# A change to a kernel

A Trainium2 kernel in raw Bass. Each change is traced through the code before it is run; then its result is given, and at the end why.

## The inputs

From the reference program:

~~~python
kernel_name = 'mk_decoder_postln_d1_seqx_r4_3c1b0a'
~~~

The reference program's inputs, by name, type and shape:

~~~text
x: float32 [16, 256, 256]
ctx_1024: float32 [16, 256, 256]
L0_attn_Wq: float32 [256, 256]
L0_attn_bq: float32 [256]
L0_attn_Wk: float32 [256, 256]
L0_attn_bk: float32 [256]
L0_attn_Wv: float32 [256, 256]
L0_attn_bv: float32 [256]
L0_attn_Wo: float32 [256, 256]
L0_attn_bo: float32 [256]
L0_xattn_in_proj_w: float32 [768, 256]
L0_xattn_in_proj_b: float32 [768]
L0_xattn_out_proj_w: float32 [256, 256]
L0_xattn_out_proj_b: float32 [256]
L0_ffn_router_weight: float32 [32, 256]
L0_ffn_router_bias: float32 [32]
L0_ffn_gate_w: float32 [32, 128, 256]
L0_ffn_up_w: float32 [32, 128, 256]
L0_ffn_down_w: float32 [32, 256, 128]
L0_ffn_shared_gate_w: float32 [256, 256]
L0_ffn_shared_up_w: float32 [256, 256]
L0_ffn_shared_down_w: float32 [256, 256]
~~~

## The kernel

This version passes the check below. Parts that the changes do not touch are left out, as marked.

~~~python
import numpy as np
import concourse.bass as bass
from concourse import mybir
from contextlib import ExitStack
import functools
P = 128
D = 256
DK = D // P
S = 256
T = S // P
H, HD = 16, 16
CH = 64
NP = H // 2
E, EI = 32, 128
GRP, GE = 4, E // 4
TOPK, TOPG = 4, 2
# ... lines 17 to 20 left out
RW = D + 2
UNROLL = 8
ROWS = 16
YS = 4
# ... lines 25 to 31 stand in the diff
    "a_v", "a_vo", "a_x1", "a_x1T", "a_x2", "a_x2T", "a_xbT", "a_z", "g_frs", "g_iota", "g_pow1", "g_pow2", "g_rs1",
    "g_rs2", "g_xc", "g_xc2", "ld_cT", "ld_const", "ld_hs", "ld_qk", "ld_vo", "ld_w", "ld_wq", "ld_we", "ld_x", "ld_xT",
    "p_av1", "p_av2", "p_den", "p_down", "p_gu", "p_hbT", "p_k", "p_out2", "p_pTa", "p_pTb", "p_prT", "p_q", "p_rank",
    "p_router", "p_s1", "p_s2", "p_setup", "p_sg", "p_spread", "p_su", "p_sum", "p_tab", "p_vo", "p_x1T", "p_x2T",
    "p_xbT", "p_z", "st_hs", "st_zrow", "v_adr", "v_fve", "v_h1", "v_hb", "v_hb1", "v_hs", "v_key", "v_msel",
    "v_mx", "v_mxa", "v_mxb", "v_nblk", "v_nmr", "v_o", "v_onehot", "v_own", "v_place", "v_r", "v_rden", "v_rep", "v_route",
    "v_setup", "v_sha", "v_shb", "v_sum", "v_tab", "v_ve1", "v_ve2", "v_yb", "v_zrow",
# ... lines 39 to 41 left out
def quarters(rows, full):
    tails = range(E + 1)
    most = 0
    for n4 in tails:
        for n3 in range(E + 1 - n4):
            for n2 in range(E + 1 - n4 - n3):
                for n1 in range(E + 1 - n4 - n3 - n2):
                    least = n1 + (QR + 1) * n2 + (2 * QR + 1) * n3 + (3 * QR + 1) * n4
                    least += (rows - least) % P
                    if least <= min(rows, QR * n1 + 2 * QR * n2 + 3 * QR * n3 + (P - 1) * n4):
                        spare = full - (rows - least) // P
# ... lines 53 to 61 left out
def slots(nseq):
    _, _, full, groups = shapes(nseq)
    every = full // groups
    out = []
    for g in range(groups):
        out += [("F", g * every + j) for j in range(every)] + [("Q", g)]
    return out + [("F", j) for j in range(groups * every, full)]
def constants(nseq):
    n, region, full, groups = shapes(nseq)
    p = np.arange(P)
    row = lambda *a: np.tile(np.concatenate(a), (P, 1))
    parts = [
        np.eye(P),
        (p[:, None] < p[None, :]),
        np.ones((P, P)),
        (p[:, None] // HD % 2 == np.arange(2)[None]),
        np.concatenate([((np.arange(62)[None] - 30) % 16 // 2 == 0) & (np.arange(62)[None] >= 30) &
                        (p[:, None] // CH == (a + np.arange(62)[None]) % 2) for a in range(2)], axis=1),
        np.concatenate([p[:, None] == 32 * q + np.arange(D)[None] // HD for q in range(4)], axis=1),
        np.tile(np.arange(E) * region + P + 1.0, (P, 1)),
        (p[:, None] <= np.arange(E)[None]),
        row(np.arange(full), np.arange(4 * groups)),
# ... lines 84 to 86 left out
        row([0, P - 1, QR - 1]),
        n * TOPK + np.arange(full + groups)[None, :] * P + p[:, None],
    ]
    at, out = 0, {}
    for name, a in zip(("ident", "before", "ones", "headmask", "denmask", "spread", "region", "upto", "number",
                        "part", "part32", "minus", "round", "nowhere"), parts):
        out[name] = (at, a.shape[1])
        at += a.shape[1]
    return out, np.concatenate([a.astype(np.float32) for a in parts], axis=1)
def build(nc, d, out):
    F32, I32 = mybir.dt.float32, mybir.dt.int32
    ALU, ACT, AX = mybir.AluOpType, mybir.ActivationFunctionType, mybir.AxisListType
    nseq = d["x"].shape[0]
    N, REGION, FULL, GROUPS = shapes(nseq)
    CC, _ = constants(nseq)
    TABLE = CC["number"][1]
    SLOTS = slots(nseq)
    BLOCKS = len(SLOTS)
    TILES = N // P
    routed = nc.dram_tensor("routed", (E * REGION, RW), F32).ap()
# ... lines 107 to 109 left out
    with ctx:
# ... lines 111 to 115 left out
        bank = [banks[:, b, :] for b in range(8)]
        const = sb("const", [P, sum(w for _, w in CC.values())])
        def c(name, rows=P):
            at, w = CC[name]
            return const[0:rows, at:at + w]
        ident = c("ident")
        b_attn = sb("b_attn", [P, DK, 4])
        b_cross = sb("b_cross", [P, DK, 2])
# ... lines 124 to 136 stand in the diff
        g_vo = sb("g_vo", [P, DK, D + 1])
        g_bias = sb("g_bias", [P, DK, 2])
        bk_masked = sb("bk_masked", [P, DK, 2])
        c_bqbk = sb("c_bqbk", [P, 1])
        c_out = sb("c_out", [P, 2, D])
        counts = sb("counts", [E, 1])
        cnt_i = sb("cnt_i", [E, 3], I32)
# ... lines 144 to 147 left out
        zrow = sb("zrow", [P, RW])
        dest_id = sb("dest_id", [P, TOPK, T], I32)
# ... lines 150 to 155 left out
        def late(at, n):
            return w_flat[:, (nseq - LATE) * SHARE + at:(nseq - LATE) * SHARE + at + n]
# ... lines 158 to 165 left out
        t12 = late(0, 1024).rearrange("p (j t s) -> p j t s", j=2, t=T)
# ... lines 167 to 203 left out
        row = [sa(f"row{u}", [P, TOPK, T, RW]) for u in range(2)]
# ... lines 205 to 222 left out
        idx = [sa(f"idx{u}", [P, T, TOPK], I32) for u in range(2)]
# ... lines 224 to 234 left out
        tab_i = sb("tab_i", [1, 2, TABLE], I32)
        onehot = sb("onehot", [E, TABLE])
        away = sb("away", [P, BLOCKS], I32)
        rowsb = [sb(f"rowsb{u}", [P, RW]) for u in range(ROWS)]
        idcol = [sb(f"idcol{u}", [P, 1], I32) for u in range(ROWS)]
# ... lines 240 to 248 left out
        f4 = [w_flat[:, u * TOPK * FT * D:(u + 1) * TOPK * FT * D].rearrange("p (k t d) -> p k t d", k=TOPK, t=FT)
# ... lines 250 to 255 left out
        SEM = {name: sem(name) for name in SEMAPHORES}
# ... lines 257 to 266 left out
        def values(engine, row, n):
            _, v = nc.values_load_multi_w_load_instructions(
                tab_i[0:1, row, n:n + UNROLL], engines=[engine], min_val=0,
                max_val=(E * REGION - (P if n < FULL else QR), (E - 1) * 3 * D)[row],
                skip_runtime_bounds_check_because="the table is clamped to the experts and their regions for any counts")
            return {n + u: v[u] for u in range(UNROLL)}
        def quarter(g):
            return range(FULL + 4 * g, FULL + 4 * g + 4)
        def loads(s):
            return sum(64 if SLOTS[a][0] == "Q" else 16 for a in range(s % ROWS, s + 1, ROWS))
        blk = ctx.enter_context(nc.Block())
        def live(i):
            return 0 <= i < nseq
# ... lines 280 to 295 stand in the diff
                e.matmul(bank[2][:, 0:1], rep[:, k, 0, :], b_attn[:, k, 1:2], start=k == 0, stop=k == DK - 1)
# ... lines 297 to 310 stand in the diff
        def pe_z(e, i):
            e.wait_ge(SEM["ld_xT"], 16 * (i + 1))
            after(e, SEM["v_key"], i - 4)
            for db in range(DK):
                for k in range(DK):
                    m = e.matmul(bank[5][:, db * S:(db + 1) * S], g_qk[:, k, db * P:(db + 1) * P], xT[:, k, :],
                                 start=k == 0, stop=k == DK - 1)
            m.then_inc(SEM["p_z"], 1)
        def pe_vo(e, i):
            after(e, SEM["a_v"], i)
            after(e, SEM["v_ve2"], i - 2)
            for t in range(T):
                for k in range(DK):
                    m = e.matmul(bank[(6, 4)[t]][:, 0:D + 1], xT[:, k, t * P:(t + 1) * P],
                                 g_vo[:, k, :], start=k == 0, stop=k == DK - 1)
# ... lines 326 to 351 left out
        def pe_k(e, i):
            for db in range(DK):
                for k in range(DK):
                    m = e.matmul(bank[1][:, db * S:(db + 1) * S], w_cross[:, k, 1, db * P:(db + 1) * P],
                                 cT[:, k, :, 0:2, :], start=k == 0, stop=k == DK - 1)
            m.then_inc(SEM["p_k"], 1)
        def pe_v(e, i):
            e.wait_ge(SEM["ld_cT"], 16 * (i + 1))
            after(e, SEM["a_vo"], min(i + 1, nseq))
            for t in range(T):
                for h in range(2):
                    for k in range(DK):
                        m = e.matmul(bank[4][:, t * D + h * P:t * D + (h + 1) * P],
                                     cT[:, k, t, h:h + 2, :].rearrange("p a c -> p (a c)"),
                                     w_cross[:, k, 2, :].rearrange("p (n h d) -> p n h d", h=2, d=HD)[:, :, h, :],
                                     start=k == 0, stop=k == DK - 1)
        def pe_q(e, i):
            e.wait_ge(SEM["a_x1T"], i + 1)
            for db in range(DK):
                for k in range(DK):
                    m = e.matmul(bank[0][:, db * S:(db + 1) * S], w_cross[:, k, 0, db * P:(db + 1) * P], x1T[:, k, :],
                                 start=k == 0, stop=k == DK - 1)
            m.then_inc(SEM["p_q"], 1)
        def pe_scores2(e, i):
            e.wait_ge(SEM["a_q"], i + 1)
            after(e, SEM["v_ve1"], min(i + 2, nseq))
            for t in range(T):
                for hf in range(DK):
                    for a in range(2):
                        for j in range(4):
                            ch, rows = 2 * t + a, slice(32 * j, 32 * j + 32)
                            at = (t * DK + hf) * 2 * CH
# ... lines 384 to 414 left out
        def pe_av2(e, i):
# ... lines 416 to 418 left out
            for t in range(T):
                for g in range(DK):
                    for a in range(2):
                        at = slice(g * S + t * P + a * CH, g * S + t * P + (a + 1) * CH)
# ... lines 423 to 426 left out
        def pe_spread(e, i):
            e.wait_ge(SEM["v_rden"], i + 1)
            for t in range(T):
                for a in range(2):
                    for g in range(DK):
                        at = slice(g * S + t * P + a * CH, g * S + t * P + (a + 1) * CH)
# ... lines 433 to 481 left out
        def pe_tables(e):
# ... lines 483 to 493 left out
            e.matmul(bank[5][0:1, TABLE:2 * TABLE - FULL], rows_full[:, :], onehot[:, FULL:TABLE], start=True, stop=True)
            e.matmul(bank[6][0:1, 0:TABLE], c("ones", E)[:, 0:1], past[:, :], start=True, stop=True)
            e.matmul(bank[6][0:1, TABLE:TABLE + FULL], nblk[:, 0:1], past[:, 0:FULL], start=True, stop=True)
            e.matmul(bank[6][0:1, TABLE + FULL:2 * TABLE], nblk[:, 1:2], past[:, FULL:TABLE], start=True, stop=True)\
                .then_inc(SEM["p_tab"], 1)
            e.wait_ge(SEM["v_adr"], 1)
            e.matmul(bank[7][:, 0:FULL], c("ones", 1), tab[:, 3, 0:FULL], start=True, stop=True)
            for q in range(4):
                m = e.matmul(bank[7][q * QR:(q + 1) * QR, FULL:FULL + GROUPS], c("ones", 1)[:, 0:QR],
                             tab[:, 3, FULL + q:TABLE:4], start=True, stop=True)
# ... lines 504 to 509 left out
        def pe_gu(e, s):
            e.wait_ge(SEM["a_xbT"], s + 1)
            kind, g = SLOTS[s]
# ... lines 513 to 516 left out
                                 xbT[s % 2][:, k * P:(k + 1) * P], start=k == 0, stop=k == DK - 1)
            if kind == "Q":
                e.wait_ge(SEM["ld_wq"], 64 * (g + 1))
            for k in range(DK if kind == "Q" else 0):
# ... lines 521 to 527 stand in the diff
            transpose(e, bank[2 + s % 4][:, 2 * EI:2 * EI + P], hb[s % 4][:, :]).then_inc(SEM["p_hbT"], 1)
        def pe_down(e, s, w):
            kind, g = SLOTS[s]
            o = bank[6 + s % 2]
            if kind == "F":
                e.wait_ge(SEM["v_hb"], s + 1)
                m = e.matmul(o[:, 0:D], hb[s % 4][:, :], w_flat[:, bass.ds(w.pop(g) + 2 * D, D)], start=True, stop=True)
            else:
# ... lines 536 to 542 stand in the diff
            return a.rearrange("p t d -> p (t d)")
        def part(g, k):
            return flat(f4[g % STEPS][:, k, 0:OUTS[g][1], :])
        def sum_rows(g):
            return bank[g % 8][:, 0:OUTS[g][1] * D]
        def sync_out(e):
            for a in range(YS):
                e.wait_ge(SEM[f"st_y{a}"], 16 * ((BLOCKS - 1 - a) // YS + 1))
            for g, (j, n) in enumerate(OUTS):
# ... lines 552 to 556 left out
        def pe_out(e):
# ... lines 558 to 572 left out
            for g in range(len(OUTS)):
# ... lines 574 to 577 left out
                for k in range(2):
                    m = e.matmul(sum_rows(g), ident, part(g, k), start=False, stop=k == 1)
                m.then_inc(SEM["p_sum"], 1)
        def vec_out(e, ch):
            def sums(g):
                u, n = g % STEPS, OUTS[g][1]
                e.wait_ge(SEM[f"ld_f{u}"], 16 * (g // STEPS + 1))
                ch(e.tensor_tensor(part(g, 3), part(g, 2), part(g, 3), ALU.add))
                e.wait_ge(SEM["p_sum"], g + 1)
                e.tensor_tensor(part(g, 3), sum_rows(g), part(g, 3), ALU.add).then_inc(SEM["v_sum"], 1)
# ... lines 588 to 594 left out
                e.tensor_scalar(fve[u][:, 0:n], fag[u][:, 0:n, 1], TOPK * TOPK * LN_EPS, None, ALU.add).then_inc(SEM["v_fve"], 1)
            def means(g):
                u, n = g % STEPS, OUTS[g][1]
                e.wait_ge(SEM["g_frs"], g + 1)
                e.scalar_tensor_tensor(fnmr[u][:, 0:n], fag[u][:, 0:n, 0], -1.0, frs[u][:, 0:n], ALU.mult, ALU.mult)\
# ... lines 600 to 605 left out
        def pool_out(e):
            for g, (j, n) in enumerate(OUTS):
# ... lines 608 to 610 left out
        def act_out(e):
            for g, (j, n) in enumerate(OUTS):
# ... lines 613 to 624 left out
        def _(e):
            pe_setup(e)
            e.wait_ge(SEM["v_setup"], 1)
            for t in range(nseq + 6):
# ... lines 629 to 631 left out
                    pe_x2T(e, t - 4)
                if live(t):
                    pe_z(e, t)
                if live(t - 4):
# ... lines 636 to 642 stand in the diff
                    if t == 0:
                        pe_setup_out(e)
                if live(t - 5):
                    pe_up(e, t - 5)
# ... lines 647 to 657 left out
                    pe_k(e, t)
                if live(t):
                    pe_prT(e, t)
                if live(t - 2):
# ... lines 662 to 668 stand in the diff
                if live(t - 2):
                    pe_spread(e, t - 2)
                if live(t - 1):
                    pe_q(e, t - 1)
# ... lines 673 to 678 left out
            e.wait_ge(SEM["v_tab"], 1)
# ... lines 680 to 685 left out
            for s in range(BLOCKS):
                if s + 3 < BLOCKS:
                    kind, n = SLOTS[s + 3]
# ... lines 689 to 693 left out
                if s + 1 < BLOCKS and SLOTS[s + 1][0] == "Q":
# ... lines 695 to 699 left out
        def act_z(e, i):
            e.wait_ge(SEM["p_z"], i + 1)
            for k in range(DK):
                m = e.activation(zT[:, k, :], bank[5][:, k * S:(k + 1) * S], ACT.Identity, bias=g_bias[:, k, 0:1])
            m.then_inc(SEM["a_z"], 1)
        def act_k(e, i):
            for k in range(DK):
                for hh in range(2):
                    places = slice(0, 4, 3) if hh == 0 else slice(1, 3)
                    m = e.activation(
                        kM[i % 2][:, k, :, :, :].rearrange("p (t a) h c -> p t (a h) c", a=2)[:, :, places, :],
                        bank[1][:, k * S:(k + 1) * S].rearrange("p (t a c) -> p t a c", a=2, c=CH),
                        ACT.Identity, scale=c("headmask")[:, hh:hh + 1], bias=bk_masked[:, k, hh:hh + 1])
        def act_v(e, i):
            for t in range(T):
                for hh in range(2):
                    for a in range(2):
                        rows = slice((a ^ hh) * CH, ((a ^ hh) + 1) * CH)
                        at = (2 * a + hh) * HD
                        m = e.activation(vM[i % 2][rows, t, :, at:at + HD],
                                         bank[4][rows, t * D + hh * P:t * D + (hh + 1) * P].rearrange("p (n d) -> p n d", d=HD),
# ... lines 721 to 728 left out
        def act_tanh(e, i):
            e.wait_ge(SEM["p_s1"], i + 1)
            for t in range(T):
                e.activation(t12[:, 0, t, :], bank[5][:, t * S:(t + 1) * S], ACT.Tanh, scale=0.5, bias=r_half[i % 2][:, t:t + 1])
                m = e.activation(t12[:, 1, t, :], bank[5][:, t * S:(t + 1) * S], ACT.Tanh, bias=r_sb[i % 2][:, t:t + 1])
# ... lines 734 to 749 left out
        def act_q(e, i):
            e.wait_ge(SEM["p_q"], i + 1)
            for k in range(DK):
                m = e.activation(qT[:, k, :], bank[0][:, k * S:(k + 1) * S], ACT.Identity, bias=b_cross[:, k, 0:1])
# ... lines 754 to 777 left out
        def act_row(e, i):
            after(e, SEM[f"st_rowa{i % 2}"], 16 * TOPK * (i // 2))
            after(e, SEM[f"st_rowb{i % 2}"], 16 * TOPK * (i // 2))
            e.activation(row[i % 2][:, :, :, 0:D],
                         x2[i % 2][:, :, :].rearrange("p (k t) d -> p k t d", k=1).to_broadcast([P, TOPK, T, D]), ACT.Copy)\
# ... lines 783 to 789 left out
        def act_sc(e, i):
            e.wait_ge(SEM["p_router"], i + 1)
            e.activation(sc[:, :, :].rearrange("p a b -> p (a b)"), bank[7][:, 0:T * E], ACT.Tanh, scale=0.5)\
                .then_inc(SEM["a_sc"], 1)
        def act_gates(e, i):
            e.wait_ge(SEM["p_sg"], i + 1)
            after(e, SEM["st_hs"], 16 * (i - 1))
            e.activation(hs[i % 2][:, :, :].rearrange("p a b -> p (a b)"), bank[6][:, :], ACT.Tanh, scale=0.5)\
# ... lines 798 to 801 left out
        def act_gb(e, s):
            e.wait_ge(SEM["p_gu"], s + 1)
            e.activation(gb[s % 4][:, :], bank[2 + s % 4][:, 0:EI], ACT.Tanh, scale=0.5).then_inc(SEM["a_gb"], 1)
        def act_hbT(e, s):
            g = SLOTS[s][1]
            e.wait_ge(SEM["p_hbT"], g + 1)
            copy(e, hbT[g % 2][:, :], bank[2 + s % 4][:, 2 * EI:2 * EI + P], "a_hbT")
        def act_wgu(e, s, w):
            kind, n = SLOTS[s]
            if kind == "F":
                if n % UNROLL == 0:
                    w.update(values(mybir.EngineType.Activation, 1, n))
# ... lines 814 to 820 stand in the diff
                if live(t):
                    act_z(e, t)
                if live(t - 4):
# ... lines 824 to 858 left out
            e.wait_ge(SEM["v_tab"], 1)
# ... lines 860 to 870 left out
            for s in range(BLOCKS):
# ... lines 872 to 875 left out
                if s + 1 < BLOCKS and SLOTS[s + 1][0] == "Q":
# ... lines 877 to 880 left out
        def vec_r(e, i, ch):
            e.wait_ge(SEM["p_vo"], i + 1)
            for t in range(T):
                m = e.tensor_scalar(r_sb[i % 2][:, t:t + 1], bank[(6, 4)[t]][:, D:D + 1],
                                    c_bqbk[:, 0:1], None, ALU.add)
            ch(m)
            e.tensor_scalar(r_half[i % 2][:, :], r_sb[i % 2][:, :], 0.5, None, ALU.mult)
            e.tensor_scalar(r_neg[i % 2][:, :], r_sb[i % 2][:, :], -1.0, None, ALU.mult).then_inc(SEM["v_r"], 1)
        def vec_th(e, i, ch):
# ... lines 890 to 898 left out
            e.tensor_tensor(nmx[:, :], mx[:, :], tenth_neg[:, :], ALU.mult).then_inc(SEM["v_mx"], 1)
        def stats(e, ch, stats, aggr, neg, ve, told, src):
# ... lines 901 to 907 left out
            e.tensor_scalar(ve[:, :], aggr[:, :, 1], LN_EPS, None, ALU.add).then_inc(SEM[told], 1)
# ... lines 909 to 939 left out
        def vec_o(e, i, ch):
# ... lines 941 to 943 left out
            e.tensor_tensor(f, bank[3][:, :], f, ALU.mult).then_inc(SEM["v_o"], 1)
# ... lines 945 to 995 left out
        def vec_hs1(e, i, ch):
            e.wait_ge(SEM["a_hg"], i + 1)
            f = hs[i % 2][:, :, :].rearrange("p a b -> p (a b)")
            e.scalar_tensor_tensor(f, f, 1.0, bank[6][:, :], ALU.add, ALU.mult).then_inc(SEM["v_h1"], 1)
        def vec_hs2(e, i, ch):
            e.wait_ge(SEM["p_su"], i + 1)
            f = hs[i % 2][:, :, :].rearrange("p a b -> p (a b)")
            e.scalar_tensor_tensor(f, f, 0.5 * TOPK, bank[7][:, :], ALU.mult, ALU.mult).then_inc(SEM["v_hs"], 1)
        def vec_key(e, i, ch):
# ... lines 1005 to 1026 left out
            e.tensor_reduce(row[i % 2][:, :, :, D].rearrange("p k t -> p t k"), mine[:, :, :, :], AX.X, ALU.add)\
                .then_inc(SEM["v_key"], 1)
        def vec_tables(e, ch):
            full, tails = slice(0, FULL), slice(FULL, TABLE)
            e.memset(step[:, full], float(P))
            e.memset(step[:, tails], float(QR))
            e.wait_ge(SEM["p_tab"], 1)
            ch(e.tensor_copy(counts[:, :], bank[7][0:E, 0:1]))
            ch(e.tensor_scalar(cnt_i[:, :], c("round", E), counts[:, 0:1], None, ALU.add))
# ... lines 1036 to 1038 left out
            ch(e.scalar_tensor_tensor(over[:, :], place[:, E:E + 1], -4.0, place[:, E + 2:E + 3], ALU.mult, ALU.add))
            ch(e.scalar_tensor_tensor(order[:, :], over[:, :], 64.0, c("minus", E), ALU.mult, ALU.add))
            e.tensor_scalar(place[:, 0:E], ident[0:E, 0:E], order[:, 0:1], None, ALU.mult).then_inc(SEM["v_place"], 1)
            e.tensor_scalar(rows_full[:, :], place[:, E:E + 1], float(P), None, ALU.mult)
            e.wait_ge(SEM["p_tab"], 2)
            ch(e.tensor_scalar(above[:, :], bank[7][0:E, 8:8 + E], order[:, 0:1], None, ALU.is_gt))
            ch(e.tensor_reduce(rank[:, :], above[:, :], AX.X, ALU.add))
            ch(e.tensor_tensor(rank[:, :], bank[7][0:E, 8 + E:9 + E], rank[:, :], ALU.add))
            ch(e.scalar_tensor_tensor(nblk[:, 1:2], rank[:, :], float(FULL), over[:, :], ALU.is_ge, ALU.mult))
# ... lines 1048 to 1059 left out
            e.tensor_scalar(tab[:, 1, :], bank[6][0:1, 0:TABLE], float(E - 1), None, ALU.min)
            ch(e.tensor_tensor(tab[:, 0, :], c("number", 1), bank[6][0:1, TABLE:2 * TABLE], ALU.subtract))
            e.tensor_tensor(tab[:, 2, :], bank[5][0:1, 0:TABLE], step[:, :], ALU.subtract)
            ch(e.tensor_tensor(tab[:, 0, :], tab[:, 0, :], step[:, :], ALU.mult))
            ch(e.tensor_tensor(tab[:, 0, tails], bank[5][0:1, TABLE:2 * TABLE - FULL], tab[:, 0, tails], ALU.add))
            e.tensor_tensor(tab[:, 3, :], tab[:, 0, :], tab[:, 2, :], ALU.subtract)
            ch(e.tensor_tensor(tab[:, 0, :], tab[:, 0, :], tab[:, 2, :], ALU.min))
            ch(e.scalar_tensor_tensor(tab[:, 0, :], tab[:, 1, :], float(REGION), tab[:, 0, :], ALU.mult, ALU.add))
            e.tensor_scalar(tab_i[:, 0, :], tab[:, 0, :], float(P), None, ALU.add).then_inc(SEM["v_adr"], 1)
            e.tensor_scalar(tab_i[:, 1, :], tab[:, 1, :], float(3 * D), None, ALU.mult).then_inc(SEM["v_tab"], 1)
            e.wait_ge(SEM["p_tab"], 5)
            e.scalar_tensor_tensor(away[:, full], bank[7][:, full], c("part")[:, 0:1], c("nowhere")[:, full],
                                   ALU.is_gt, ALU.mult)
            ch(e.scalar_tensor_tensor(away[:, FULL:], bank[7][:, FULL:FULL + GROUPS], c("part32")[:, 0:1],
                                      c("nowhere")[:, FULL:], ALU.is_gt, ALU.mult))
        def vec_hb(e, s):
            e.wait_ge(SEM["a_gb"], s + 1)
            e.scalar_tensor_tensor(hb1[s % 2][:, :], gb[s % 4][:, :], 1.0, bank[2 + s % 4][:, 0:EI],
                                   ALU.add, ALU.mult).then_inc(SEM["v_hb1"], 1)
            e.wait_ge(SEM["v_hb1"], s + 1)
            e.tensor_tensor(hb[s % 4][:, :], hb1[s % 2][:, :], bank[2 + s % 4][:, EI:2 * EI], ALU.mult)\
                .then_inc(SEM["v_hb"], 1)
        def vec_idx(e, s):
            kind, n = SLOTS[s]
            at = n if kind == "F" else FULL + n
            e.wait_ge(SEM[f"ld_row{s % ROWS}"], loads(s))
            e.tensor_tensor(idcol[s % ROWS][:, :], rowsb[s % ROWS][:, D + 1:RW].bitcast(I32), away[:, at:at + 1],
                            ALU.max)
        def vec_yb(e, s):
            e.wait_ge(SEM["p_down"], s + 1)
            after(e, SEM[f"st_y{s % YS}"], 16 * (s // YS))
            e.scalar_tensor_tensor(yb[s % YS][:, :], bank[6 + s % 2][:, 0:D], rowsb[s % ROWS][:, D:D + 1],
                                   rowsb[s % ROWS][:, 0:D], ALU.mult, ALU.add).then_inc(SEM["v_yb"], 1)
# ... lines 1093 to 1114 stand in the diff
            e.memset(tmp[:, :, :], -BIG)
            e.memset(ev[:, :, :], -BIG)
# ... lines 1117 to 1131 stand in the diff
                if live(t - 2):
                    vec_sha(e, t - 2, ch)
                if live(t - 2):
                    vec_mxb(e, t - 2, ch)
                if live(t):
# ... lines 1137 to 1146 stand in the diff
                    vec_route(e, t - 4, ch)
                if live(t - 4):
                    vec_hs1(e, t - 4, ch)
                if live(t - 4):
# ... lines 1151 to 1174 left out
        def pool_xc(e, i):
            e.wait_ge(SEM["ld_x"], 16 * (i + 1))
            after(e, SEM["a_x1"], i)
            for t in range(T):
                m = e.tensor_tensor(xc[:, t, :], x_sb[:, t, :], c_out[:, 0, :], ALU.add)
            m.then_inc(SEM["g_xc"], 1)
        def pool_rs1(e, i):
# ... lines 1182 to 1184 left out
            e.tensor_tensor(nmr1[:, :], neg1[:, :], rs1[:, :], ALU.mult).then_inc(SEM["g_rs1"], 1)
        def pool_rs2(e, i):
# ... lines 1187 to 1189 left out
            e.tensor_tensor(nmr2[i % 2][:, :], neg2[i % 2][:, :], rs2[i % 2][:, :], ALU.mult).then_inc(SEM["g_rs2"], 1)
        def pool_xc2(e, i):
            for t in range(T):
                m = e.tensor_tensor(xc2[i % 2][:, t, :], x1[i % 2][:, t, :], c_out[:, 1, :], ALU.add)
            m.then_inc(SEM["g_xc2"], 1)
        def pool_scattera(e, i):
            e.wait_ge(SEM["v_key"], i + 1)
            after(e, SEM["p_s2"], min(i + 4, nseq))
            for k in range(TOPK):
                e.indirect_dma_start(routed, bass.IndirectOffsetOnAxis(ap=idx[i % 2][:, 0, k:k + 1], axis=0),
                                     row[i % 2][:, k, 0, :], None).then_inc(SEM[f"st_rowa{i % 2}"], 16)
        def pool_scatterb(e, i):
            after(e, SEM["p_s2"], min(i + 5, nseq))
            for k in range(TOPK):
                e.indirect_dma_start(routed, bass.IndirectOffsetOnAxis(ap=idx[i % 2][:, 1, k:k + 1], axis=0),
                                     row[i % 2][:, k, 1, :], None).then_inc(SEM[f"st_rowb{i % 2}"], 16)
# ... lines 1206 to 1212 stand in the diff
                if live(t - 5):
                    pool_scattera(e, t - 5)
                if live(t):
# ... lines 1216 to 1222 left out
            for n in range(BLOCKS):
                e.wait_ge(SEM["v_yb"], n + 1)
                e.indirect_dma_start(y, bass.IndirectOffsetOnAxis(ap=idcol[n % ROWS][:, :], axis=0), yb[n % YS][:, :],
# ... lines 1226 to 1228 left out
        def _(e):
            def load_xT(e, i):
                after(e, SEM["p_s1"], i)
                e.dma_start(xT[:, :, :], d["xT"][bass.ds(i, 1), :, :].rearrange("a p (k s) -> p (a k) s", k=DK))\
                    .then_inc(SEM["ld_xT"], 16)
            def load_x(e, i):
                after(e, SEM["g_xc"], i)
                e.dma_start(x_sb[:, :, :], d["x"][bass.ds(i, 1), :, :].rearrange("a (t p) d -> p (a t) d", p=P))\
                    .then_inc(SEM["ld_x"], 16)
            def load_c(e, i):
                after(e, SEM["p_k"], i)
                e.dma_start(cT[:, :, :, :, :].rearrange("p k t a s -> p (k t a s)"),
                            d["ctxT"][bass.ds(i, 1), :, :].rearrange("a p s -> p (a s)"))\
                    .then_inc(SEM["ld_cT"], 16)
            def store_hs(e, i):
                e.wait_ge(SEM["v_hs"], i + 1)
# ... lines 1245 to 1263 stand in the diff
            e.dma_start(w_cross[:, :, :, :], d["w_cross"]).then_inc(SEM["ld_const"], 16)
            e.dma_start(bias_router[:, :], d["bias_router"]).then_inc(SEM["ld_const"], 16)
            load_c(e, 0)
# ... lines 1267 to 1270 left out
            for t in range(nseq + 6):
# ... lines 1272 to 1278 left out
                    store_hs(e, t - 6)
                if 0 < t <= nseq - LATE:
                    load_rest(e, t - 1)
# ... lines 1282 to 1299 stand in the diff
                    at.update(values(mybir.EngineType.SP, 0, n))
                if kind == "Q" and n % 2 == 0:
                    at.update(values(mybir.EngineType.SP, 0, FULL + 4 * n))
                if s >= ROWS:
                    e.wait_ge(SEM[f"st_y{s % YS}"], 16 * ((s - ROWS) // YS + 1))
                if kind == "F":
                    e.dma_start(rowsb[s % ROWS][:, :], routed[bass.ds(at.pop(n), P), :])\
                        .then_inc(SEM[f"ld_row{s % ROWS}"], 16)
                else:
# ... lines 1309 to 1316 stand in the diff
            sync_out(e)
_SHARED = ("w_attn", "b_attn", "b_cross", "bo_rows", "w_cross", "bias_router", "w_router", "w_shared_in",
           "w_shared_out", "w_expert")
def layouts(i):
    f = lambda n: np.asarray(i[n])
    rows = lambda w: w.reshape(DK, P, *w.shape[1:]).swapaxes(0, 1)
    x, ctx = f("x"), f("ctx_1024")
    cols = lambda a: a.transpose(0, 2, 1).reshape(-1, DK, P, S).transpose(0, 2, 1, 3).reshape(-1, P, DK * S)
    ip, ib = f("L0_xattn_in_proj_w"), f("L0_xattn_in_proj_b")
    gu = np.concatenate([f("L0_ffn_gate_w"), f("L0_ffn_up_w")], axis=1)
    gu = gu.transpose(2, 0, 1).reshape(DK, P, E, 2 * EI).transpose(1, 2, 0, 3).reshape(P, E, 2 * D)
    return {
# ... lines 1329 to 1336 stand in the diff
        "bo_rows": np.stack([f("L0_attn_bo"), f("L0_xattn_out_proj_b")])[None],
        "w_cross": np.stack([rows(ip[:D].T), rows(ip[D:2 * D].T), rows(ip[2 * D:].T),
                             rows(f("L0_xattn_out_proj_w").T)], axis=2),
        "bias_router": np.tile(f("L0_ffn_router_bias"), (P, 1)),
        "w_router": rows(f("L0_ffn_router_weight").T),
        "w_shared_in": rows(np.concatenate([f("L0_ffn_shared_gate_w"), f("L0_ffn_shared_up_w")], axis=0).T),
        "w_shared_out": rows(f("L0_ffn_shared_down_w").T),
        "w_expert": np.concatenate([gu, f("L0_ffn_down_w").transpose(2, 0, 1)], axis=2),
        "const": constants(x.shape[0])[1],
    }
def kernel(**inputs):
# ... lines 1348 to 1350 left out
    arrays = {name: np.ascontiguousarray(a) for name, a in layouts(inputs).items()}
# ... lines 1352 to 1358 left out
~~~

## The check

Each version is built for the chip and then run in the instruction-level simulator with its race detector on. The run must end, and the outputs must be finite and agree with the reference within bounds. A version can fail by a data race, a semaphore race, a deadlock, NaN or inf, wrong values, a read of memory that it has not written, or a refusal by the build. The simulator fills memory that was never written with NaN and refuses most reads of bytes that still belong to an earlier tile. The race detector takes semaphore waits and drains, with what follows from them, as order. Queue order serves between TensorE's matmuls and transposes, except in the row-tile case below; on another engine it does not order a compute instruction's write after an earlier compute instruction's read, whatever the distance. It also counts as data races, when nothing orders them, two engines on one PSUM bank and 32-partition quadrant, reads included; two matmuls from different row tiles of one tiling mode into one bank and quadrant; and two Pool instructions in which different Q7 cores both read or both write the same 16 partitions, the cores being counted from each operand's start partition. A wait on an engine's compute instruction covers its earlier compute instructions. Most reads of SBUF or PSUM bytes last written under another tensor's name are refused, padding included.

## Change 1, to the kernel above

~~~diff
--- before.py
+++ after.py
@@ -25,7 +25,7 @@
 FT = 2
 STEPS = 12
 QR = P // 4
-LAG = 6
+ZERO = (4, 5, 6, 7)
 VW = 2 * 2 * HD
 SEMAPHORES = (
     "a_gb", "a_hbT", "a_hg", "a_norm", "a_num", "a_pTb", "a_pr", "a_prT", "a_q", "a_row", "a_sc", "a_sha", "a_shb", "a_tanh",
@@ -124,13 +124,15 @@
         w_early = sb("w_early", [P, DK * 4 * D + DK * 2 * SH])
         w_cross = w_early[:, 0:DK * 4 * D].rearrange("p (k j n) -> p k j n", k=DK, j=4)
         w_shared_in = w_early[:, DK * 4 * D:].rearrange("p (k n) -> p k n", k=DK)
-        wq = w_early[:, :].rearrange("p (q n) -> p q n", q=4)
+        w_mix = w_early[:, :].rearrange("p (q n) -> p q n", q=4)
         w_router = sb("w_router", [P, DK, E])
         bias_router = sb("bias_router", [P, E])
         w_shared_out = sb("w_shared_out", [P, DK, D])
         w_expert = sb("w_expert", [P, E, 3 * D])
         w_flat = w_expert[:, :, :].rearrange("p e n -> p (e n)")
-        w_attn = w_flat[:, E * 3 * D - DK * 4 * D:].rearrange("p (k j n) -> p k j n", k=DK, j=4)
+        wa = w_flat[:, E * 3 * D - DK * (4 * D + 1):].rearrange("p (k n) -> p k n", k=DK)
+        wq, wk, wk_bk, wv, wo = (wa[:, :, a:b] for a, b in ((0, D), (D, 2 * D), (D, 2 * D + 1), (2 * D + 1, 3 * D + 1),
+                                                            (3 * D + 1, 4 * D + 1)))
         bo_rows = w_flat[0:1, DK * 3 * P:DK * 3 * P + 2 * D].rearrange("p (j n) -> p j n", j=2)
         rep = w_flat[:, 0:DK * 3 * P].rearrange("p (k j n) -> p k j n", k=DK, j=3)
         g_qk = sb("g_qk", [P, DK, D])
@@ -280,16 +282,19 @@
         def transpose(e, o, i):
             return e.transpose(o, i, ident)
         def pe_setup(e):
+            e.wait_ge(SEM["v_zrow"], 1)
+            for _ in range(5):
+                e.matmul(bank[7][:, 0:D], zrow[:, 0:P], zrow[:, 0:D], start=True, stop=True)
             e.wait_ge(SEM["ld_qk"], 16 * 2)
             for db in range(DK):
                 for k in range(DK):
-                    e.matmul(bank[0][:, db * D:(db + 1) * D], w_attn[:, k, 0, db * P:(db + 1) * P],
-                             w_attn[:, k, 1, :], start=k == 0, stop=k == DK - 1)
-            for j in range(2):
-                for db in range(DK):
-                    for k in range(DK):
-                        m = e.matmul(bank[1][:, 2 * j + db:2 * j + db + 1], w_attn[:, k, 1 - j, db * P:(db + 1) * P],
-                                     b_attn[:, k, j:j + 1], start=k == 0, stop=k == DK - 1)
+                    m = e.matmul(bank[4 * db][:, 0:D + 1], wq[:, k, db * P:(db + 1) * P], wk_bk[:, k, :],
+                                 start=k == 0, stop=k == DK - 1)
+            m.then_inc(SEM["p_setup"], 1)
+            for db in range(DK):
+                for k in range(DK):
+                    m = e.matmul(bank[1][:, db:db + 1], wk[:, k, db * P:(db + 1) * P], b_attn[:, k, 0:1],
+                                 start=k == 0, stop=k == DK - 1)
             m.then_inc(SEM["p_setup"], 1)
             e.wait_ge(SEM["v_rep"], 1)
             for k in range(DK):
@@ -297,14 +302,14 @@
             e.wait_ge(SEM["ld_vo"], 16)
             for db in range(DK):
                 for k in range(DK):
-                    m = e.matmul(bank[3][:, db * D:(db + 1) * D], w_attn[:, k, 2, db * P:(db + 1) * P],
-                                 w_attn[:, k, 3, :], start=k == 0, stop=k == DK - 1)
+                    m = e.matmul(bank[3][:, db * D:(db + 1) * D], wv[:, k, db * P:(db + 1) * P], wo[:, k, :],
+                                 start=k == 0, stop=k == DK - 1)
             m.then_inc(SEM["p_setup"], 1)
         def pe_setup_out(e):
             e.wait_ge(SEM["ld_const"], 16 * 5)
-            for j, (w, wi) in enumerate(((w_attn, 3), (w_cross, 3))):
+            for j, w in enumerate((wo, w_cross[:, :, 3, :])):
                 for k in range(DK):
-                    e.matmul(bank[2][:, j * D:(j + 1) * D], rep[:, k, 1 + j, :], w[:, k, wi, :],
+                    e.matmul(bank[2][:, j * D:(j + 1) * D], rep[:, k, 1 + j, :], w[:, k, :],
                              start=k == 0, stop=False)
                 m = e.matmul(bank[2][:, j * D:(j + 1) * D], c("ones", 1), bo_rows[:, j, :], start=False, stop=True)
             m.then_inc(SEM["p_setup"], 1)
@@ -521,7 +526,7 @@
                 for q in range(4):
                     at = k * P + q * QR
                     m = e.matmul(o[q * QR:(q + 1) * QR, 0:2 * EI], xbT[s % 2][:, at:at + QR],
-                                 wq[:, q, k * D:(k + 1) * D], start=k == 0, stop=k == DK - 1)
+                                 w_mix[:, q, k * D:(k + 1) * D], start=k == 0, stop=k == DK - 1)
             m.then_inc(SEM["p_gu"], 1)
         def pe_hbT(e, s):
             e.wait_ge(SEM["v_hb"], s + 1)
@@ -536,7 +541,7 @@
                 e.wait_ge(SEM["a_hbT"], g + 1)
                 for q in range(4):
                     m = e.matmul(o[q * QR:(q + 1) * QR, 0:D], hbT[g % 2][:, q * QR:(q + 1) * QR],
-                                 wq[:, q, 2 * D:3 * D], start=True, stop=True)
+                                 w_mix[:, q, 2 * D:3 * D], start=True, stop=True)
             m.then_inc(SEM["p_down"], 1)
         OUTS = [(j, min(FT, TILES - 1 - j)) for j in range(0, TILES - 1, FT)] + [(TILES - 1, 1)]
         def flat(a):
@@ -636,7 +641,7 @@
                     pe_router(e, t - 4)
                 if live(t):
                     if t == 0:
-                        e.wait_ge(SEM["v_setup"], 2)
+                        e.wait_ge(SEM["v_setup"], 3)
                     pe_vo(e, t)
                 if live(t):
                     pe_scores1(e, t)
@@ -662,7 +667,7 @@
                     pe_den(e, t - 2)
                 if live(t):
                     if t == 0:
-                        e.wait_ge(SEM["v_setup"], 3)
+                        e.wait_ge(SEM["v_setup"], 4)
                     pe_av1(e, t)
                 if live(t - 2):
                     pe_av2(e, t - 2)
@@ -814,7 +819,9 @@
                 e.activation(wgu[s % WG][:, :], w_flat[:, bass.ds(w.pop(n), DK * D)], ACT.Copy)
         @blk.scalar
         def _(e):
-            e.wait_ge(SEM["v_setup"], 1)
+            e.wait_ge(SEM["v_zrow"], 1)
+            e.activation(t12[:, 0, 0, 0:1], zrow[:, 0:1], ACT.Tanh)
+            e.wait_ge(SEM["v_setup"], 2)
             for t in range(nseq + 6):
                 if live(t - 4):
                     act_x2T(e, t - 4)
@@ -1093,22 +1100,9 @@
         @blk.vector
         def _(e):
             ch = Own(e, "v_own")
+            e.memset(zrow[:, :], 0.0).then_inc(SEM["v_zrow"], 1)
             e.memset(half_neg[:, :], -0.5)
             e.memset(tenth_neg[:, :], -0.1)
-            e.memset(zrow[:, :], 0.0).then_inc(SEM["v_zrow"], 1)
-            e.wait_ge(SEM["v_zrow"], 1)
-            e.wait_ge(SEM["ld_qk"], 16 * 2)
-            for k in range(DK):
-                for j, b in enumerate((b_attn[:, k, 0:1], b_attn[:, k, 2:3], b_attn[:, k, 3:4])):
-                    m = e.tensor_scalar(rep[:, k, j, :], zrow[:, 0:P], b, None, ALU.add)
-            m.then_inc(SEM["v_rep"], 1)
-            e.wait_ge(SEM["p_setup"], 1)
-            e.tensor_copy(g_qk[:, :, :].rearrange("p a b -> p (a b)"), bank[0][:, :])
-            e.tensor_copy(g_vo[:, :, D], bank[1][:, DK:2 * DK])
-            e.tensor_copy(g_bias[:, :, :], bank[1][:, 0:4].rearrange("p (j k) -> p k j", j=2)).then_inc(SEM["v_setup"], 1)
-            e.wait_ge(SEM["p_setup"], 2)
-            e.tensor_copy(g_vo[:, :, 0:D], bank[3][:, :].rearrange("p (a b) -> p a b", a=DK))
-            e.tensor_copy(c_bqbk[:, :], bank[2][:, 0:1]).then_inc(SEM["v_setup"], 1)
             e.memset(fhalf[:, :], -0.5)
             e.memset(gs[:, :, :], -BIG)
             e.memset(gv[:, :, :], -BIG)
@@ -1117,15 +1111,22 @@
             for u in range(2):
                 e.memset(vM[u][:, :, :, :], 0.0)
             ch(e.memset(macc[:, :, :], 0.0))
-            e.wait_ge(SEM["g_iota"], 1)
-            for u in range(2):
-                m = e.tensor_scalar(row[u][:, :, :, D + 1].bitcast(I32), dest_id[:, :, :], float(u * T), None, ALU.add)
-            ch(m)
-            e.wait_ge(SEM["ld_const"], 16 * 5)
+            e.wait_ge(SEM["ld_qk"], 16 * 2)
             for k in range(DK):
-                for hh in range(2):
-                    m = e.tensor_scalar(bk_masked[:, k, hh:hh + 1], c("headmask")[:, hh:hh + 1], b_cross[:, k, 1:2], None,
-                                        ALU.mult)
+                for j, b in enumerate((b_attn[:, k, 0:1], b_attn[:, k, 2:3], b_attn[:, k, 3:4])):
+                    m = e.tensor_scalar(rep[:, k, j, :], zrow[:, 0:P], b, None, ALU.add)
+            m.then_inc(SEM["v_rep"], 1)
+            e.wait_ge(SEM["p_setup"], 1)
+            for db in range(DK):
+                m = e.tensor_copy(g_qk[:, db, :], bank[4 * db][:, 0:D])
+            m.then_inc(SEM["v_setup"], 1)
+            for db in range(DK):
+                e.tensor_copy(g_vo[:, db, D:D + 1], bank[4 * db][:, D:D + 1])
+            e.wait_ge(SEM["p_setup"], 2)
+            e.tensor_copy(g_bias[:, :, 0], bank[1][:, 0:DK]).then_inc(SEM["v_setup"], 1)
+            e.wait_ge(SEM["p_setup"], 3)
+            e.tensor_copy(g_vo[:, :, 0:D], bank[3][:, :].rearrange("p (a b) -> p a b", a=DK))
+            e.tensor_copy(c_bqbk[:, :], bank[2][:, 0:1]).then_inc(SEM["v_setup"], 1)
             for t in range(nseq + 6):
                 if live(t - 2):
                     vec_mxa(e, t - 2, ch)
@@ -1137,10 +1138,21 @@
                     vec_r(e, t, ch)
                 if live(t - 2):
                     vec_shb(e, t - 2, ch)
+                if t == 0:
+                    e.wait_ge(SEM["g_iota"], 1)
+                    for u in range(2):
+                        m = e.tensor_scalar(row[u][:, :, :, D + 1].bitcast(I32), dest_id[:, :, :], float(u * T), None,
+                                            ALU.add)
+                    ch(m)
+                    e.wait_ge(SEM["ld_const"], 16 * 5)
+                    for k in range(DK):
+                        for hh in range(2):
+                            m = e.tensor_scalar(bk_masked[:, k, hh:hh + 1], c("headmask")[:, hh:hh + 1],
+                                                b_cross[:, k, 1:2], None, ALU.mult)
                 if live(t):
                     vec_th(e, t, ch)
                     if t == 0:
-                        e.wait_ge(SEM["p_setup"], 3)
+                        e.wait_ge(SEM["p_setup"], 4)
                         e.tensor_copy(c_out[:, :, :].rearrange("p a b -> p (a b)"), bank[2][:, :])\
                             .then_inc(SEM["v_setup"], 1)
                 if live(t - 4):
@@ -1206,7 +1218,7 @@
         @blk.gpsimd
         def _(e):
             e.iota(dest_id[:, :, :], [[N, TOPK], [1, T]], base=-2 * T, channel_multiplier=TILES).then_inc(SEM["g_iota"], 1)
-            e.wait_ge(SEM["v_setup"], 3)
+            e.wait_ge(SEM["v_setup"], 4)
             for t in range(nseq + 6):
                 if live(t - 6):
                     pool_scatterb(e, t - 6)
@@ -1245,19 +1257,21 @@
                 e.dma_start(inner[:, i * DK * S:(i + 1) * DK * S], hs[i % 2][:, :, :].rearrange("p k s -> p (k s)"))\
                     .then_inc(SEM["st_hs"], 16)
             def load_rest(e, i):
-                if i == 0:
-                    e.dma_start(routed.rearrange("(e r) w -> r e w", e=E)[0:P, :, :],
-                                zrow[:, :].rearrange("p (e w) -> p e w", e=1).to_broadcast([P, E, RW]))\
+                if i in ZERO:
+                    part = E // len(ZERO)
+                    at = ZERO.index(i) * part
+                    e.dma_start(routed.rearrange("(e r) w -> r e w", e=E)[0:P, at:at + part, :],
+                                zrow[:, :].rearrange("p (e w) -> p e w", e=1).to_broadcast([P, part, RW]))\
                         .then_inc(SEM["st_zrow"], 16)
                 if i == nseq - LATE:
                     e.wait_ge(SEM["p_s2"], nseq)
                 e.dma_start(w_flat[:, bass.ds(i * SHARE, SHARE)],
                             d["w_expert"].rearrange("p e n -> p (e n)")[:, bass.ds(i * SHARE, SHARE)])\
                     .then_inc(SEM["ld_we"], 16)
-            e.dma_start(w_attn[:, :, 0:2, :], d["w_attn"][:, :, 0:2, :]).then_inc(SEM["ld_qk"], 16)
+            e.dma_start(wa[:, :, 0:2 * D + 1], d["w_attn"][:, :, 0:2 * D + 1]).then_inc(SEM["ld_qk"], 16)
             e.dma_start(b_attn[:, :, :], d["b_attn"]).then_inc(SEM["ld_qk"], 16)
             load_xT(e, 0)
-            e.dma_start(w_attn[:, :, 2:4, :], d["w_attn"][:, :, 2:4, :]).then_inc(SEM["ld_vo"], 16)
+            e.dma_start(wa[:, :, 2 * D + 1:], d["w_attn"][:, :, 2 * D + 1:]).then_inc(SEM["ld_vo"], 16)
             e.dma_start(const[:, :], d["const"]).then_inc(SEM["ld_const"], 16)
             e.dma_start(b_cross[:, :, :], d["b_cross"]).then_inc(SEM["ld_const"], 16)
             e.dma_start(bo_rows[:, :, :], d["bo_rows"]).then_inc(SEM["ld_const"], 16)
@@ -1282,18 +1296,18 @@
                 if nseq < t <= nseq + LATE:
                     load_rest(e, t - 1 - LATE)
             e.wait_ge(SEM["v_adr"], 1)
-            e.wait_ge(SEM["st_zrow"], 16)
+            e.wait_ge(SEM["st_zrow"], 16 * len(ZERO))
             for u in range(2):
                 e.wait_ge(SEM[f"st_rowa{u}"], 16 * TOPK * nseq // 2)
             for u in range(2):
                 e.wait_ge(SEM[f"st_rowb{u}"], 16 * TOPK * nseq // 2)
-            def load_wq(g):
-                if g % 2 == 0:
+            def load_wq(g, q):
+                if q == 0 and g % 2 == 0:
                     wanted.update(values(mybir.EngineType.SP, 1, FULL + 4 * g))
-                if g > 0:
+                if q == 0 and g > 0:
                     e.wait_ge(SEM["p_down"], SLOTS.index(("Q", g - 1)) + 1)
-                for q, a in enumerate(quarter(g)):
-                    e.dma_start(wq[:, q, :], d["w_expert"].rearrange("p e n -> p (e n)")[:, bass.ds(wanted.pop(a), 3 * D)])                        .then_inc(SEM["ld_wq"], 16)
+                at = wanted.pop(FULL + 4 * g + q)
+                e.dma_start(w_mix[:, q, :], d["w_expert"].rearrange("p e n -> p (e n)")[:, bass.ds(at, 3 * D)])                    .then_inc(SEM["ld_wq"], 16)
             at, wanted = {}, {}
             for s, (kind, n) in enumerate(SLOTS):
                 if kind == "F" and n % UNROLL == 0:
@@ -1309,8 +1323,9 @@
                     for q, a in enumerate(quarter(n)):
                         e.dma_start(rowsb[s % ROWS][q * QR:(q + 1) * QR, :], routed[bass.ds(at.pop(a), QR), :])\
                             .then_inc(SEM[f"ld_row{s % ROWS}"], 16)
-                if s >= LAG and SLOTS[s - LAG][0] == "Q":
-                    load_wq(SLOTS[s - LAG][1])
+                for q in range(4):
+                    if s > q and SLOTS[s - 1 - q][0] == "Q":
+                        load_wq(SLOTS[s - 1 - q][1], q)
                 if s == ROWS:
                     e.wait_ge(SEM["st_hs"], 16 * nseq)
                     e.dma_start(hs_sb[:, :, :, :].rearrange("p i k s -> p (i k s)"), inner[:, :]).then_inc(SEM["ld_hs"], 16)
@@ -1329,8 +1344,8 @@
         "x": x,
         "xT": cols(x),
         "ctxT": cols(ctx).reshape(-1, P, DK * T, 2, CH)[:, :, :, [0, 1, 0], :].reshape(-1, P, 3 * DK * T * CH),
-        "w_attn": np.stack([rows(f("L0_attn_Wq")), rows(f("L0_attn_Wk")), rows(f("L0_attn_Wv")),
-                            rows(f("L0_attn_Wo").T)], axis=2),
+        "w_attn": np.concatenate([rows(f("L0_attn_Wq")), rows(f("L0_attn_Wk")), rows(f("L0_attn_bk"))[:, :, None],
+                                  rows(f("L0_attn_Wv")), rows(f("L0_attn_Wo").T)], axis=2),
         "b_attn": np.stack([rows(f("L0_attn_bq")), rows(f("L0_attn_bk")), rows(f("L0_attn_bv")),
                             rows(ib[2 * D:])], axis=2),
         "b_cross": np.stack([rows(ib[:D]), rows(ib[D:2 * D])], axis=2),
~~~

### Trace

1. The diff, hunk by hunk.
   - `LAG` goes and `ZERO = (4, 5, 6, 7)` comes.
   - `wq` over `w_early` becomes `w_mix`. `w_attn` becomes `wa` with 4D+1 columns per k, at the end of `w_flat`, with views wq, wk, wk_bk, wv, wo.
   - `pe_setup`: five warm matmuls in bank 7, g_qk in banks 0 and 4 (257 columns), bias in bank 1, one more `p_setup` increment.
   - `pe_setup_out`, `pe_gu`, `pe_down`: renamed operands.
   - PE waits on `v_setup`: 2→3, 3→4. ACT: a dummy Tanh into `t12`, wait 1→2. Pool: wait 3→4.
   - Vector: memsets first, then setup; the row ids and `bk_masked` move into t == 0, after `vec_r`.
   - SP: routed zeroing in four parts, new `wa` loads, `st_zrow` wait 64, quarter loads at s = slot+1..slot+4.
   - Host layout of `w_attn`.

2. Layout. Each host row is Wq at 0:256, Wk at 256:512, bk at 512, Wv at 513:769 and Wo at 769:1025. The views use (0,D), (D,2D), (D,2D+1), (2D+1,3D+1), (3D+1,4D+1), which agree. `rows(bk)` is [P, DK], so `[:, :, None]` concatenates on axis 2. Loads 0:513 and 513:1025 cover every column. The data is fp32, so an odd column is still a multiple of 4 bytes, as the Trainium skill's operand start alignment asks. The block starts at 24576-2050 = 22526 instead of 22528. Whether a `late` buffer ends in those two columns lies in omitted lines.

3. Algebra. `bank[4 * db]` column n is the sum over Wq rows times [Wk | bk], so columns 0:256 are old g_qk and column 256 is old `bank[1][:, 2+db]`. Vector copies column D into `g_vo[:, db, D]`. `bank[1][:, db]` uses wk and b_attn column 0, which is old j = 0, and goes to `g_bias[:, :, 0]`. The printed reader, `act_z`, takes `g_bias[:, k, 0:1]`. Column 1 is now unwritten, and no printed line reads it. A 257-column output is 1028 bytes, inside one bank.

4. Setup counts. PE raises `p_setup` at g_qk (1), bias (2), vo (3), out (4). Vector waits 1, 2, 3 and, inside t == 0, 4. Vector raises `v_setup` after g_qk (1), g_bias (2), g_vo with c_bqbk (3), c_out (4). PE needs g_qk for `pe_z`: wait 1. ACT needs g_bias: wait 2. `pe_vo` needs g_vo: wait 3. Pool reads c_out: wait 4. All consistent.

5. Can banks collide in setup? After p_setup 1 Vector reads banks 0 and 4, while PE writes banks 1, 2 and 3, then bank 5 in `pe_z`. Vector reads bank 1 after 2, when PE is on 2 and 3. It reads 3 and 2 after 3, when PE is at most on 5. `pe_vo` writes banks 6 and 4 only after `v_setup` 3, which covers the earlier bank 4 reads. `pe_setup_out` writes bank 2 later still. Bank 7's warm matmuls have no reader. Closed.

6. Is `zrow` written before its readers? PE and ACT wait `v_zrow` 1. Vector drops its own wait, but `ch(e.memset(macc...))` stands before the `rep` ops. In `vec_r` `ch(m)` separates dependent ops, so `ch` is a completion wait that covers earlier Vector instructions. The widths 0:128 and 0:256 fit RW = 258. The dummy Tanh writes one `t12` column, and `act_tanh` later rewrites it on the same engine.

7. Can t == 0 deadlock? Vector reaches `vec_r(0)`, which waits `p_vo`; PE needs `v_setup` 3, already given. `g_iota` comes from Pool's first instruction, before its wait. The five `ld_const` loads (const, b_cross, bo_rows, w_cross, bias_router) are issued before SP's loop, behind `load_xT(0)`, whose `after` count is 0. Then `vec_th(0)`, then p_setup 4: PE reaches `pe_setup_out` after `pe_scores1(0)` without needing `v_setup` 4. Pool's wait for 4 ends. No cycle is printed.

8. Are the moved writes seen by their readers? The row ids are read by scatters at t = 5 after `v_key`, long after. `act_row` writes columns 0:D only.
   `bk_masked` is tighter: `act_k(0)` reads it. Formerly it was written before `vec_r(0)`, so any chain through `v_r` 1 covered it. Now `v_r` 1 comes first, and only a later Vector increment covers it, the first printed candidates being those of `vec_th(0)` (`v_mx` follows that work) and `v_setup` 4. `pe_k` itself has no wait and precedes the PE's `v_setup` 4 wait at `pe_av1`. ACT's wait of 2 does not cover it either. The deciding lines, the ACT loop order (824 to 858), are left out. If `act_k(0)` stands after the softmax step of sequence 0, which depends on `vec_th`, the order holds; if it stands before, it is a race. This stays open.

9. Early memsets. vM, gs, gv, tmp, ev, macc are now cleared before `p_setup` 1. Formerly they ran after p_setup 2, while `pe_setup_out` still had wo to read, so they could not overlap wo. Overlap with the wq, wk or wv columns alone would be a strange layout; the declarations are left out. vM is cleared before `v_setup` 2, which ACT waits for.

10. Zeroing. Parts of 8 experts at i = 4..7 give at = 0, 8, 16, 24, so all 32 experts, if nseq is at least 8. `load_rest` sees i = 0..nseq-LATE-1 in the first branch and nseq-LATE..nseq-1 in the second, each once. The wait is 64, the full count of four DMAs. The parts write rows 0:128 of each region, while scatters go from base P upward (`region + P + 1.0` less one), so their overlap in time touches different rows. The reads of `routed` come after the wait.

11. Quarter loads. For Q slot m, q = 0..3 are issued at s = m+1..m+4. The earlier version required a slot m+6, so m+4 exists for the last group as well. `wanted` gets FULL+4g..+7 at even g, q = 0; the pops take FULL+4g+q, each once. For g > 0 the wait on `p_down` of the previous Q stands at q = 0, and q = 1..3 follow on SP, so PE has finished reading `w_mix`. For g = 0 the `v_adr` wait follows `p_tab`, after all PE work with w_cross and w_shared_in.

12. Can `ld_wq` be met by wrong increments? `pe_gu` waits 64(g+1). Group g+1's DMAs are issued after `p_down` of Q slot g, itself after that wait, so they cannot fill the count. Could SP block itself? At s = m+q+1 the `st_y` wait concerns slot s-16, at most m-12, which needs no weights of group g. At m+1 with g > 0 it waits for the previous Q slot, whose four quarters were issued if slots between Qs number at least 3; with FULL far above the group count this holds. Closed.

13. Weighing. Counts, banks, weight algebra and SP pacing close. The riskiest new access is the ACT read of `bk_masked` in `act_k(0)`, whose Vector write now follows `v_r` 1. No printed line puts `act_k(0)` ahead of the `vec_th(0)` dependence, and none closes it fully. The two extra low columns of `wa` come second. Both rest on omitted lines and neither follows from the print, so the forecast is a pass, with a data race on `bk_masked` as the main alternative.

Verdict before the run: it passes the check (chance of passing: 66 in 100).

### Result

The version failed with a data race.

~~~text
RaceCondition: Single-core race (core 0)
READ(tab_i_tile) without proper synchronization with prior op WRITE(tab_i_tile) which is DVE instruction #1280, but this READ is only synchronized with DVE instructions through #1279.
Prior Instruction I-11246 : DVE TensorScalarPtr out=[dt.int32@tab_i_tile_set+176:[[352, 1], [1, 176]]] in=[dt.float32@tab_tile_set+176:[[704, 1], [1, 176]], 768] op0=AluOpType.mult reverse0=False op1=AluOpType.bypass reverse1=False apply_transpose=False is_tensor_scalar_addr=False is_scalar_tensor_tensor=False is_tensor_tensor_scan=False negate_second_output=False  update:S[v_tab]++1
Current Instruction I-14310 :  SP TensorLoad out=[R[SP_tmp_load_tab_i_tile_14302], R[SP_tmp_load_tab_i_tile_14303], R[SP_tmp_load_tab_i_tile_14304], R[SP_tmp_load_tab_i_tile_14305], R[SP_tmp_load_tab_i_tile_14306], R[SP_tmp_load_tab_i_tile_14307], R[SP_tmp_load_tab_i_tile_14308], R[SP_tmp_load_tab_i_tile_14309]] in=[dt.int32@tab_i_tile_set+304:[[352, 1], [1, 8]]] 
~~~

## Trying a fix

The write is DVE #1280, `tab_i[:, 1, :]`, which raises `v_tab`; SP is ordered only through #1279. Row 1 starts at 176, and the read at 304 begins at column 128. That column fits `FULL + 4 * g` with g = 0, hence FULL = 128, GROUPS = 12 and the first Q at slot 10. Formerly `load_wq(0)` ran at s = 10 + LAG = 16, behind the first `st_y` wait of `s >= ROWS`; that store follows PE work queued after PE's `v_tab` wait. The new `for q in range(4)` loop reads at s = 11, where SP has waited only for `v_adr`. The repair can supply `v_tab` before SP reads row 1. Inside `load_wq`, just before `values`, it leaves the earlier row 0 reads on `v_adr`. The other printed row 1 readers belong to engines that already wait for `v_tab`.

~~~diff
--- before.py
+++ after.py
@@ -1304,4 +1304,5 @@
             def load_wq(g, q):
                 if q == 0 and g % 2 == 0:
+                    e.wait_ge(SEM["v_tab"], 1)
                     wanted.update(values(mybir.EngineType.SP, 1, FULL + 4 * g))
                 if q == 0 and g > 0:
~~~

The wait counts the increment of the reported write itself, so every row 1 read on SP follows it. Vector raises `v_tab` right after `v_adr` without waiting for SP, so no cycle forms, and a count of 1 stays met for later groups. What remains is a fault that this race hid: the earlier writes into `w_early` against users in left-out lines, or `bk_masked` from step 8. The stop this late makes the latter less likely. Chance of passing: 88 in 100.

The patched version passed the check.

The run confirms that the order on `v_tab` was what the check missed, and that no second fault that the check finds lay behind it, neither in `w_early` nor over `bk_masked`; the patched version was not run on a chip. At s = 11 SP had passed more than the `v_adr` wait: the waits for `st_zrow`, `st_rowa` and `st_rowb` also stand before its slot loop, but none of them orders SP after the write of row 1. The patch cures the fault and keeps the earlier quarter loads. From the second even g on, its wait is already met. Waiting for `v_tab` beside SP's `v_adr` wait would do too, but would hold the row 0 reads as well.

## Why change 1 failed

A wait on an engine's compute instruction covers its earlier compute instructions, not its next one: that is the check's rule. The Trainium skill, under "PSUM — Partial Sum Buffer", ties an attached increment to its own instruction's completion, so the order is missing on a chip too. Before the change only the chain through the stored output of slot 0 supplied it. Whether stale data would appear was not run. By the time of the read SP has issued the row loads of twelve slots, so stale data seems unlikely, but that is inferred.

The trace in hindsight. Step 11 left a gap. It said "`wanted` gets FULL+4g..+7 at even g" and counted the pops, but never asked which increment covers row 1 of `tab_i`. It used the `v_adr` wait only for reuse of `w_mix`. The two adjacent lines ending in `v_adr` and `v_tab` show that the wait stops one write short.

Step 12 looked at the `st_y` wait only as a possible block, not as the order it gave. From print, the old read at m+6 had that wait only if m was at least 10. The new read at m+1 has it only if m is at least 15. Its "FULL far above the group count" is true and does give the 3 slots between Qs that its deadlock argument needs. It says nothing about an order before the first read of row 1. Step 13's "SP pacing close" is false as far as it covers that read, and so is its choice of the `bk_masked` read as the riskiest new access.

Step 8's suspicion over `bk_masked` is in the patched version unchanged, so the check does not object to it.

To carry over. When a change moves a read earlier in a queue, list every wait the old position had already passed, and check that the remaining waits cover the exact write, since an increment on the instruction just before that write does not.
